# A change to a kernel

A Trainium2 kernel in raw Bass. Each change is traced through the code before it is run; then its result is given, and at the end why.

## The inputs

From the reference program:

~~~python
kernel_name = 'mk_decoder_postln_d1_seqx_r4_5d1401'
~~~

The reference program's inputs, by name, type and shape:

~~~text
x: float32 [32, 112, 256]
ctx_1024: float32 [32, 375, 256]
L0_attn_Wq: float32 [256, 256]
L0_attn_bq: float32 [256]
L0_attn_Wk: float32 [256, 256]
L0_attn_bk: float32 [256]
L0_attn_Wv: float32 [256, 256]
L0_attn_bv: float32 [256]
L0_attn_Wo: float32 [256, 256]
L0_attn_bo: float32 [256]
L0_xattn_in_proj_weight: float32 [768, 256]
L0_xattn_in_proj_bias: float32 [768]
L0_xattn_out_proj_weight: float32 [256, 256]
L0_xattn_out_proj_bias: float32 [256]
L0_xattn_lambda_q1: float32 [8]
L0_xattn_lambda_k1: float32 [8]
L0_xattn_lambda_q2: float32 [8]
L0_xattn_lambda_k2: float32 [8]
L0_ffn_gate_w: float32 [8, 256]
L0_ffn_w1: float32 [8, 1024, 256]
L0_ffn_w2: float32 [8, 256, 1024]
L0_ffn_w3: float32 [8, 1024, 256]
~~~

## The kernel

This version passes the check below. Parts that the changes do not touch are left out, as marked.

~~~python
from contextlib import ExitStack
import concourse.bass as bass
from concourse import mybir
F32 = mybir.dt.float32
F16 = mybir.dt.float16
I32 = mybir.dt.int32
ACT = mybir.ActivationFunctionType
ALU = mybir.AluOpType
AX = mybir.AxisListType
B, T, D = 32, 112, 256
S, SC = 375, 125
H, DH = 16, 16
KD = D // 128
NT = B * T
EXP, FF = 8, 1024
LAMBDA_INIT = 0.2
EPS = 1e-5
VW = DH + 1
VROW = H * VW
# ... lines 20 to 22 left out
WSCALE = 64.0
WCOLS = 2 * KD * FF + FF // 128 * D
CUTS = B // EXP
CUT = WCOLS // CUTS
class Phase:
    def __init__(self, nc, ctx, name):
        self.nc, self.ctx, self.name, self.semaphores = nc, ctx, name, []
    def clear(self):
        self.nc.clear_and_free_semaphores(self.semaphores)
        self.semaphores = []
    def sb(self, name, shape, dt):
        return self.ctx.enter_context(self.nc.sbuf_tensor(f"{self.name}_{name}", shape, dt))
    def ps(self, name, shape, dt=F32):
        return self.ctx.enter_context(self.nc.psum_tensor(f"{self.name}_{name}", shape, dt))
    def sem(self, name):
        self.semaphores.append(self.nc.alloc_semaphore(f"{self.name}_{name}"))
        return self.semaphores[-1]
    def sems(self, name, n):
        return [self.sem(f"{name}{i}") for i in range(n)]
def wait(eng, sem, value):
    if not isinstance(value, int) or value > 0:
        eng.wait_ge(sem, value)
SELF_SCALE = 1.0 / D ** 0.5
# ... lines 46 to 76 left out
def front(nc, a, stack_q, stack_k, cross_q, cross_k, cross_v, x1, ckst, cqst, ident, last_query):
# ... lines 78 to 82 left out
    on = lambda b: 0 <= b < B
    is_px = lambda n: n % 4 == 0
    with ExitStack() as ctx:
        ph = Phase(nc, ctx, "front")
# ... lines 87 to 112 left out
        stats = ph.sb("stats", [T, nb, 6], F32)
        mv = ph.sb("mv", [T, nb, 2], F32)
        small = ph.sb("small", [T, nb, 4], F32)
# ... lines 116 to 140 left out
        recip_ready, stats_ready, mv_ready, x_bias_ready, small_ready, y_ready, y_hi_ready, q_hi_ready = (
# ... lines 142 to 155 left out
        with nc.Block() as block:
            @block.sync
            def _(sp):
# ... lines 159 to 256 left out
            def _(pool):
# ... lines 258 to 302 left out
            def _(act):
# ... lines 304 to 307 left out
                def high_half(n, j):
# ... lines 309 to 313 left out
                    nc.scalar.activation(t_hi[:, s, j, 0:width(n)], bank_proj[k % 2][:, 0:width(n)], ACT.Identity,
                                         bias=bias_t[:, i, m:m + 1]).then_inc(t_hi_ready, 1)
                for c in range(-4, B + 4):
                    n = c + 4
                    for e in range(parts):
# ... lines 319 to 323 left out
                        if on(c):
# ... lines 325 to 327 left out
                            nc.scalar.activation(probs[:, k % 7], bank_score[e % 2][0:T, 0:4 * T], ACT.Exp,
                                                 scale=SELF_SCALE).then_inc(probs_ready, 1)
                        if e == 2 and on(c - 3):
# ... lines 331 to 335 left out
                            nc.scalar.activation(y[:, p], r[:, p], ACT.Identity, scale=small[:, p, 1:2],
                                                 bias=small[:, p, 3:4]).then_inc(y_ready, 1)
# ... lines 338 to 354 left out
                        if e == 2 and on(c - 4):
# ... lines 356 to 358 left out
                            for m in range(KD):
                                nc.scalar.activation(q_hi[:, b % nb, m], bank_of("query")[:, m * T:(m + 1) * T], ACT.Identity,
                                                     bias=bias_t[:, 3, m:m + 1]).then_inc(q_hi_ready, 1)
# ... lines 362 to 365 left out
            def _(dve):
# ... lines 367 to 373 left out
                def evacuate(n, j):
# ... lines 375 to 387 left out
                    if is_px(n):
                        u = n // 4
                        wait(dve, probs_used, parts * (4 * u - 4))
                        rows, out, i = T, val[:, u % 2, tile, 0:VROW], 0
                    else:
                        wait(dve, values_out[s], values_stored(n) - 16)
                        rows, out, i = SC, v[:, s, tile], 1
# ... lines 395 to 446 left out
            def _(pe):
                pe.wait_ge(ident_ready, 5)
                def project(n, j):
# ... lines 450 to 462 left out
                    for at, (kd, wt, xt) in enumerate(terms):
# ... lines 464 to 467 left out
                        else:
                            rows = T if is_px(n) else SC
# ... lines 470 to 505 left out
                def step(c, name):
# ... lines 507 to 509 left out
                    for back in range(at - 2, at - 2 * len(names), -2):
                        before, turn_back = names[back % len(names)], back // len(names)
# ... lines 512 to 563 left out
ROW = D + 4
CAP = NT + 256
BLOCK = 256
BT = BLOCK // 128
LARGE, SMALL = 28, 8
BLOCKS = LARGE + SMALL
LISTED = LARGE + SMALL // 2
FC = FF // 128
DUMMY = EXP * CAP
# ... lines 573 to 577 left out
GROUPS, CHUNKS = UNITS // 4, S // SC
PARTS = GROUPS * CHUNKS
CROSS_SCALE = 1.0 / (DH // 2) ** 0.5
# ... lines 581 to 596 left out
def tiles(j):
    return 1 if IS_SMALL[j] else BT
def tiles_before(j):
    return sum(tiles(i) for i in range(max(j, 0)))
def slot_tiles_before(j, p):
    return sum(tiles(i) for i in range(p, j, 2))
# ... lines 603 to 611 left out
    last = PARTS * (turns - 1) + RANK_AT
# ... lines 613 to 635 left out
def cross(nc, a, cross_k, cross_q, cross_v, x1, w_halves, routed, acc, rows, table_i, table_f, w, kst, qst, ident, first_rows, last_query, before):
# ... lines 637 to 639 left out
    on = lambda b: 0 <= b < B
    pair_w = 4 * T
    with ExitStack() as ctx:
        ph = Phase(nc, ctx, "cross")
# ... lines 644 to 657 left out
        stats = ph.sb("stats", [T, nb, 6], F32)
        mv = ph.sb("mv", [T, nb, 2], F32)
        small = ph.sb("small", [T, nb, 4], F32)
# ... lines 661 to 667 left out
        over = lambda name, *n: ph.sb(name, [T, *n, ROUTE_MOST, EXP], F32)
# ... lines 669 to 691 left out
        done = ph.sb("done", [128, LISTED, EXP], F32)
# ... lines 693 to 711 left out
        consts_loaded, consts_ready, power_ready, stacks_ready, lam_ready, lam_prod_ready = (ph.sem(s) for s in (
            "consts_loaded", "consts_ready", "power_ready", "stacks_ready", "lam_ready", "lam_prod_ready"))
        loaded, val_loaded, x_loaded = (ph.sems(s, nb) for s in ("loaded", "val_loaded", "x_loaded"))
# ... lines 715 to 720 left out
        recip_ready, weight_ready, stats_ready, mv_ready, x_bias_ready, small_ready, y_ready = (
# ... lines 722 to 732 left out
        piece = CUT // pieces
        consts = 7
        loads = 16 * TERMS * 5
        stacks_loaded = lambda b: loads * (b // nb + (0 if b % nb < 2 else 1))
        first, last = -lead - 1, B + 3
# ... lines 738 to 740 left out
        with nc.Block() as block:
            @block.sync
            def _(sp):
# ... lines 744 to 789 left out
            def _(pool):
# ... lines 791 to 825 left out
                def split_weights(b, group, ready):
                    wait(pool, ew_loaded, 16 * (b + 1))
                    wait(pool, ew_stored, 16 * b)
                    for i in range(pieces):
                        cols = slice(i * piece, (i + 1) * piece)
                        n = pieces * b + i + 1
                        pool.tensor_scalar(ew_big[:, cols], ew[:, cols], WSCALE, None, ALU.mult).then_inc(ew_big_ready, 1)
                        wait(pool, ew_big_ready, n)
                        if i == pieces - 1 and on(b + 1):
                            pool.dma_start(ew[:], a["experts"][b + 1]).then_inc(ew_loaded, 16)
# ... lines 836 to 841 left out
                    pool.dma_start(w_halves[b], ew_half[:]).then_inc(ew_stored, 16)
                for c in range(first, last):
                    if on(c):
# ... lines 845 to 847 left out
                        pool.tensor_tensor(x_bias[:, p], x_in[:, p], b_out[:], ALU.add).then_inc(x_bias_ready, 1)
                    if on(c - 1):
                        b = c - 1
                        p = b % nb
                        wait(pool, mv_ready, b + 1)
                        pool.tensor_tensor(small[:, p, 0:1], mv[:, p, 1:2], power[:, 1:2], ALU.add).then_inc(small_ready, 1)
                        wait(pool, small_ready, 4 * b + 1)
                        pool.tensor_tensor(small[:, p, 1:2], small[:, p, 0:1], power[:, 0:1], ALU.pow).then_inc(small_ready, 1)
                        wait(pool, small_ready, 4 * b + 2)
                        pool.tensor_tensor(small[:, p, 2:3], mv[:, p, 0:1], small[:, p, 1:2], ALU.mult).then_inc(small_ready, 1)
                        wait(pool, small_ready, 4 * b + 3)
                        pool.tensor_tensor(small[:, p, 3:4], small[:, p, 2:3], power[:, 2:3], ALU.mult).then_inc(small_ready, 1)
# ... lines 860 to 867 left out
            def _(act):
# ... lines 869 to 872 left out
                def step_read(b, name):
                    p = b % nb
                    wait(act, full[name], b + 1)
                    if name in ("row0", "row1"):
                        h = int(name[-1])
                        wait(act, row_loaded[h][p], 16 * (b // nb))
                        nc.scalar.activation(neg_mx[:, p, h], bank[0:16, 0:T], ACT.Copy, scale=-1.0).then_inc(read[name], 1)
# ... lines 880 to 892 left out
                for c in range(first, last):
                    for e in range(PARTS):
                        if on(c):
# ... lines 896 to 898 left out
                            nc.scalar.activation(probs[:, e % PROBS], bank_score[e % 2][0:SC, 0:4 * T], ACT.Exp,
                                                 scale=CROSS_SCALE).then_inc(probs_ready, 1)
# ... lines 901 to 903 left out
                        if e == NORMALISE_AT and on(c - 1):
# ... lines 905 to 907 left out
                            nc.scalar.activation(rows[:, b, 0:D], r[:, p], ACT.Identity, scale=small[:, p, 1:2],
                                                 bias=small[:, p, 3:4]).then_inc(y_ready, 1)
# ... lines 910 to 916 left out
                        for turn in (1, 2, 3):
# ... lines 918 to 923 left out
                            nc.scalar.activation(ex[:, :, 0:size], gap[:, :, 0:size], ACT.Exp, scale=-1.0).then_inc(ex_ready, 1)
# ... lines 925 to 928 left out
            def _(dve):
                def difference(at):
                    if at == 0:
                        dve.wait_ge(consts_loaded, 16 * consts)
                        for i in range(2):
                            nc.vector.tensor_tensor(lam_prod[:, i], lam_in[:, 2 * i], lam_in[:, 2 * i + 1], ALU.mult).then_inc(lam_prod_ready, 1)
                        dve.wait_ge(lam_prod_ready, 2)
                        for i in range(2):
                            nc.vector.tensor_reduce(lam[:, i:i + 1], lam_prod[:, i], AX.X, ALU.add).then_inc(lam_ready, 1)
# ... lines 938 to 941 left out
                    nc.vector.tensor_scalar(lam[:, 5:6], lam[:, 4:5], LAMBDA_INIT, LAMBDA_INIT - 1.0,
                                            ALU.add, ALU.mult).then_inc(lam_ready, 1)
                    nc.vector.memset(coef[:], 1.0 - LAMBDA_INIT).then_inc(lam_ready, 1)
                    dve.wait_ge(lam_ready, 6)
                    nc.vector.tensor_scalar(coef[:, 1:2], coef[:, 1:2], 1.0 / (1.0 - LAMBDA_INIT), lam[:, 5:6],
                                            ALU.mult, ALU.mult).then_inc(consts_ready, 1)
                    dve.wait_ge(consts_ready, 1)
                def normalise(b, h):
                    p = b % nb
                    name = f"out{h}"
                    us = slice(16 * h, 16 * h + 16)
                    unit = bank[0:T, :].rearrange("p (u w) -> p u w", w=32)
                    wait(dve, full[name], b + 1)
                    nc.vector.reciprocal(recip[:, p, us], unit[:, :, DH]).then_inc(recip_ready, 1)
                    wait(dve, recip_ready, 2 * b + h + 1)
                    branch = lambda a, i: a.rearrange("p (h i) w -> p h i w", i=2)[:, :, i]
                    part = prod[:, p].rearrange("p (h w) -> p h w", w=DH)
                    if h == 1:
                        wait(dve, read["out0"], b + 1)
                    for i, to in enumerate((part, branch(unit, 1)[:, :, 0:DH])):
                        nc.vector.scalar_tensor_tensor(
                            out=to, in0=branch(unit, i)[:, :, 0:DH], scalar=coef[:, i:i + 1],
                            in1=branch(recip[:, p, us][:, :, None].to_broadcast([T, 16, DH]), i),
                            op0=ALU.mult, op1=ALU.mult).then_inc(weight_ready, 1)
                    wait(dve, weight_ready, 2 * (2 * b + h + 1))
                    wait(dve, full["heads"], b - nb + 1)
                    nc.vector.tensor_tensor(heads[:, p, 128 * h:128 * h + 128].rearrange("p (h w) -> p h w", w=DH),
                                            branch(unit, 1)[:, :, 0:DH], part, ALU.add).then_inc(read[name], 1)
                tt, reduce = nc.vector.tensor_tensor, nc.vector.tensor_reduce
                def route(n, at):
# ... lines 972 to 988 left out
                    elif at == 4:
                        after(3)
                        tt(pick[:, 0:size], equal[:, 0:size], of_expert(prio[:]), ALU.mult).then_inc(route_ops, 1)
# ... lines 992 to 997 left out
                    elif at == 7:
                        after(6)
                        nc.vector.scalar_tensor_tensor(out=second[:, 0:size], in0=onehot[:, 0, 0:size], scalar=-BIG, in1=s,
                                                       op0=ALU.mult, op1=ALU.add).then_inc(route_ops, 1)
# ... lines 1002 to 1008 left out
                    elif at == 10:
                        after(9)
                        tt(pick[:, 0:size], equal[:, 0:size], of_expert(prio[:]), ALU.mult).then_inc(route_ops, 1)
# ... lines 1012 to 1017 left out
                    elif at == 13:
                        after(12)
                        tt(both[:, lo:hi], onehot[:, 0, 0:size], onehot[:, 1, 0:size], ALU.add).then_inc(both_ready, 1)
                    elif at == 14:
                        nc.vector.scalar_tensor_tensor(out=absv[:, 0:size], in0=s, scalar=-1.0, in1=s,
                                                       op0=ALU.mult, op1=ALU.max).then_inc(route_ops, 1)
# ... lines 1024 to 1027 left out
                    elif at == 16:
                        after(15)
                        wait(dve, gap_ready, n + 1)
                        nc.vector.scalar_tensor_tensor(out=keep[:, :, 0:size], in0=factor[:, :, 0:size], scalar=JITTER,
                                                       in1=gap[:, :, 0:size], op0=ALU.mult, op1=ALU.is_ge).then_inc(route_ops, 1)
                    elif at == 17:
                        after(16)
                        wait(dve, ex_ready, n + 1)
                        tt(picked[:, :, 0:size], ex[:, :, 0:size], keep[:, :, 0:size], ALU.mult).then_inc(route_ops, 1)
                    elif at == 18:
                        after(17)
                        reduce(den[:, :, 0:size], picked[:, :, 0:size], AX.X, ALU.add).then_inc(route_ops, 1)
                    elif at == 19:
                        after(18)
                        for i in range(2):
                            nc.vector.reciprocal(rows[:, lo:hi, D + 2 + i], den[:, i, 0:size]).then_inc(route_ops, 1)
                    elif at == 20:
                        tt(named[:, 0:size], onehot[:, 0, 0:size], of_expert(expert[:]), ALU.mult).then_inc(route_ops, 1)
                    elif at == 21:
                        after(21)
                        reduce(rows[:, lo:hi, D + 1], named[:, 0:size], AX.X, ALU.add).then_inc(route_ops, 1)
                    elif at == PARTS + 5:
                        wait(dve, rank_full, n + 1)
                        wait(dve, rank_read, n)
                        tt(place[:, 0:size], bank[0:T, 0:size * EXP].rearrange("p (b e) -> p b e", e=EXP),
                           of_expert(base[0:T]), ALU.add).then_inc(route_ops, 1)
                    elif at == PARTS + 6:
                        after(23)
                        tt(base[:], bank[:, 256:256 + EXP], base[:], ALU.add).then_inc(rank_read, 1)
                        for i in range(2):
                            tt(pos[:, i, 0:size], place[:, 0:size], onehot[:, i, 0:size], ALU.mult).then_inc(route_ops, 1)
                    elif at == PARTS + 7:
                        after(25)
                        reduce(slot[:, :, 0:size], pos[:, :, 0:size], AX.X, ALU.add).then_inc(route_ops, 1)
# ... lines 1062 to 1064 left out
                for c in range(first, last):
                    for e in range(PARTS):
                        g, k = divmod(e, CHUNKS)
                        if e == AGGREGATE_AT and on(c - 1):
                            wait(dve, stats_ready, c)
# ... lines 1070 to 1077 left out
                        if e == AGGREGATE_AT and on(c - 1):
                            p = (c - 1) % nb
                            nc.vector.bn_aggr(mv[:, p], stats[:, p]).then_inc(mv_ready, 1)
# ... lines 1081 to 1084 left out
                        if e == READ_AT["proj"][0] and on(c - 1):
# ... lines 1086 to 1090 left out
                            nc.vector.tensor_tensor(r[:, p], bank[0:T, 0:D], x_bias[:, p], ALU.add).then_inc(read["proj"], 1)
                            wait(dve, read["proj"], b + 1)
                            nc.vector.bn_stats(stats[:, p], r[:, p]).then_inc(stats_ready, 1)
# ... lines 1094 to 1153 left out
                for at in range(2):
                    small = lambda a: halves(a)[:, :, at]
# ... lines 1156 to 1159 left out
                then(v.tensor_scalar(tb["wexp"][:], table_f[:, 0], float(EXP - 1), float(CUTS), ALU.min, ALU.mult))
                also(v.tensor_copy(table_i[:, 0], tb["row"][:]))
                then(v.tensor_copy(table_i[:, 1], tb["wexp"][:]))
            @block.tensor
            def _(pe):
                def scores(b, e):
                    g, k = divmod(e, CHUNKS)
                    p = b % nb
                    if e == 0:
                        wait(pe, loaded[p], stacks_loaded(b))
# ... lines 1170 to 1174 left out
                def maxima(b, n):
                    p = b % nb
                    if n == 0:
                        wait(pe, loaded[p], stacks_loaded(b))
# ... lines 1179 to 1200 left out
                def step(c, name):
# ... lines 1202 to 1204 left out
                    for back in range(at - 1, at - 2 * len(names), -1):
                        before, turn_back = names[back % len(names)], back // len(names)
                        of = c + STEP_AT[before][1] + turn_back
                        if on(of):
                            wait(pe, read[before], of + 1)
                            break
                    if name in ("row0", "row1"):
                        h = int(name[-1])
                        wait(pe, max_read, 2 * GROUPS * b + GROUPS * (h + 1))
                        last = nc.tensor.transpose(bank[0:16, 0:T], mx[:, p, 16 * h:16 * h + 16], ident[0:T, 0:T])
                    elif name in ("out0", "out1"):
# ... lines 1216 to 1220 left out
                        for g in range(4):
                            last = nc.tensor.transpose(bank[0:T, 128 * g:128 * g + 128], outs[:, h, g * T:(g + 1) * T], ident[:])
                    elif name == "heads":
                        wait(pe, read["out0"], b + 1)
                        wait(pe, read["out1"], b + 1)
                        for k in range(KD):
                            last = nc.tensor.transpose(bank[:, k * T:(k + 1) * T], heads[:, p, 128 * k:128 * k + 128], ident[0:T, 0:T])
                    elif name == "proj":
                        if b == 0:
                            wait(pe, consts_loaded, 16 * consts)
# ... lines 1231 to 1233 left out
                    elif name == "turn":
                        wait(pe, y_ready, b + 1)
                        for k in range(KD):
                            last = nc.tensor.transpose(bank[:, k * T:(k + 1) * T], rows[:, b, 128 * k:128 * k + 128], ident[0:T, 0:T])
# ... lines 1238 to 1258 left out
                for c in range(first, last):
                    for e in range(PARTS):
# ... lines 1261 to 1265 left out
                        if k == 1:
                            b, before = (c, g - 1) if g else (c - 1, GROUPS - 1)
                            if on(b):
                                weigh(b, before)
                        for name, (at, lag) in STEP_AT.items():
                            if at == e and on(c + lag):
                                step(c, name)
                        n = group_to_rank(c)
# ... lines 1274 to 1280 stand in the diff
        x_hi = ph.sb("x_hi", [128, 2, KD, BLOCK], F16)
        x_lo = ph.sb("x_lo", [128, 2, KD, BLOCK], F16)
        gated = ph.sb("gated", [128, 2, BLOCK], F32)
        hid = ph.sb("hid", [128, 2, BLOCK], F32)
        h_hi = ph.sb("h_hi", [128, 2, FC, BLOCK], F16)
        h_lo = ph.sb("h_lo", [128, 2, FC, BLOCK], F16)
        first = ph.sb("first", [128, 2, BT], F32)
        other = ph.sb("other", [128, 2, BT], F32)
        part1 = ph.sb("part1", [128, 2, BT], F32)
        part2 = ph.sb("part2", [128, 2, BT], F32)
        share = ph.sb("share", [128, 2, BT], F32)
        dest_i = ph.sb("dest_i", [128, 2, BT], I32)
        y = ph.sb("y", [128, 2, BT, D], F32)
        bank_x = ph.ps("bank_x", [128, 512])
        bank_h = [ph.ps(f"bank_h{i}", [128, 512]) for i in range(4)]
        bank_y = [ph.ps(f"bank_y{i}", [128, 512]) for i in range(BT)]
        w_loaded, rows_loaded, y_stored = ph.sems("w_loaded", 3), ph.sems("rows_loaded", 2), ph.sems("y_stored", 2)
        x_turned, x_hi_ready, x_ready, h_full, gated_ready, hid_ready, h_hi_ready, h_ready, y_full, y_ready = (
# ... lines 1299 to 1304 stand in the diff
            return w_slot(j)[:, col // CUT, half, col % CUT:col % CUT + n]
        w13 = lambda j, half, mat, k, f: cols(j, half, (mat * KD + k) * FF + f * 128, 128)
        w2 = lambda j, half, f: cols(j, half, 2 * KD * FF + f * D, D)
        with nc.Block() as block:
            @block.sync
            def _(sp):
                def load_rows(j):
                    p, n = j % 2, 128 * tiles(j)
                    row = sp.value_load(table_i[0:1, 0, j:j + 1], min_val=0, max_val=DUMMY)
                    wait(sp, x_turned, j - 1)
                    wait(sp, meta_done, j - 1)
                    sp.dma_start(rows[:, p, 0:tiles(j)], routed[bass.ds(row, n), :].rearrange("(i p) n -> p i n", p=128)
                                 ).then_inc(rows_loaded[p], 16)
                def load_weights(j):
                    expert = sp.value_load(table_i[0:1, 1, j:j + 1], min_val=0, max_val=CUTS * (EXP - 1))
                    wait(sp, y_full, tiles_before(j - 2))
                    sp.dma_start(w_slot(j).rearrange("p q h n -> p q (h n)"),
                                 weights[bass.ds(expert, CUTS)].rearrange("q p h n -> p q (h n)")).then_inc(w_loaded[j % 3], 16)
                for c in range(-1, BLOCKS):
                    if c >= 0 and on(c + 1):
                        load_rows(c + 1)
                    if c == 0:
# ... lines 1327 to 1345 stand in the diff
                    p, n = j % 2, 128 * tiles(j)
                    wait(act, x_turned, j + 1)
                    wait(act, h_full, FC * (j - 1))
                    nc.scalar.activation(x_hi[:, p, :, 0:n], bank_x[:].rearrange("p (k t) -> p k t", k=KD)[:, :, 0:n],
                                         ACT.Copy).then_inc(x_hi_ready, 1)
                def h_high(j, f):
                    p, n = j % 2, 128 * tiles(j)
# ... lines 1353 to 1362 stand in the diff
                                             scale=1.0 / WSCALE).then_inc(gated_ready, 1)
                        if f:
                            h_high(j, f - 1)
# ... lines 1366 to 1376 stand in the diff
                    p, n = j % 2, 128 * tiles(j)
                    wait(dve, x_hi_ready, j + 1)
                    wait(dve, h_full, FC * (j - 1))
                    nc.vector.tensor_tensor(x_lo[:, p, :, 0:n], bank_x[:].rearrange("p (k t) -> p k t", k=KD)[:, :, 0:n],
                                            x_hi[:, p, :, 0:n], ALU.subtract).then_inc(x_ready, 1)
                def h_low(j, f):
                    p, n = j % 2, 128 * tiles(j)
                    wait(dve, h_hi_ready, FC * j + f + 1)
                    nc.vector.tensor_tensor(h_lo[:, p, f, 0:n], hid[:, f % 2, 0:n], h_hi[:, p, f, 0:n], ALU.subtract).then_inc(h_ready, 1)
                def destinations(j):
                    p, bt = j % 2, tiles(j)
                    col = lambda c: rows[:, p, 0:bt, D + c]
                    wait(dve, rows_loaded[p], 16 * (j // 2 + p))
                    wait(dve, y_stored[p], 16 * slot_tiles_before(j, p))
                    nc.vector.tensor_tensor(first[:, p, 0:bt], col(1), table_f[:, 0, j:j + 1].to_broadcast([128, bt]), ALU.is_equal).then_inc(meta, 1)
                    wait(dve, meta, 4 * j + 1)
                    nc.vector.tensor_scalar(other[:, p, 0:bt], first[:, p, 0:bt], -1.0, 1.0, ALU.mult, ALU.add).then_inc(meta, 1)
                    nc.vector.tensor_tensor(part1[:, p, 0:bt], first[:, p, 0:bt], col(2), ALU.mult).then_inc(meta, 1)
                    wait(dve, meta, 4 * j + 3)
                    nc.vector.tensor_tensor(part2[:, p, 0:bt], other[:, p, 0:bt], col(3), ALU.mult).then_inc(meta, 1)
# ... lines 1397 to 1404 stand in the diff
                    for f in range(FC):
                        wait(dve, gated_ready, FC * j + f + 1)
                        wait(dve, h_ready, FC * j + f - 1)
                        nc.vector.tensor_tensor(hid[:, f % 2, 0:n], bank_h[f % 4][:, BLOCK:BLOCK + n], gated[:, f % 2, 0:n],
# ... lines 1409 to 1419 stand in the diff
                    p = j % 2
                    wait(pe, rows_loaded[p], 16 * (j // 2 + p))
                    wait(pe, x_ready, j)
                    for k in range(KD):
                        for i in range(tiles(j)):
                            last = nc.tensor.transpose(bank_x[:, k * BLOCK + i * 128:k * BLOCK + i * 128 + 128],
                                                       rows[:, p, i, k * 128:(k + 1) * 128], ident[:])
                    last.then_inc(x_turned, 1)
                turn(0)
                for j in range(BLOCKS):
                    p, n = j % 2, 128 * tiles(j)
                    wait(pe, x_ready, j + 1)
                    wait(pe, w_loaded[j % 3], 16 * (j // 3 + (1 if j % 3 else 0)))
                    for f in range(FC):
                        wait(pe, hid_ready, FC * j + f - 3)
                        for mat in range(2):
                            terms = [(k, wh, xt) for k in range(KD) for wh, xt in ((0, x_hi), (1, x_hi), (0, x_lo))]
                            for at, (k, wh, xt) in enumerate(terms):
                                last = nc.tensor.matmul(bank_h[f % 4][:, mat * BLOCK:mat * BLOCK + n], w13(j, wh, mat, k, f),
                                                        xt[:, p, k, 0:n], start=at == 0, stop=at == len(terms) - 1)
                        last.then_inc(h_full, 1)
                        if f == 3 and on(j + 1):
                            turn(j + 1)
                    for f in range(FC):
                        wait(pe, h_ready, FC * j + f + 1)
                        for i in range(tiles(j)):
                            if f == 0 and j:
                                wait(pe, y_ready, tiles_before(j))
                            for at, (ht, wh) in enumerate(((h_hi, 0), (h_hi, 1), (h_lo, 0))):
                                end = f == FC - 1 and at == TERMS - 1
                                last = nc.tensor.matmul(bank_y[i][:, 0:D], ht[:, p, f, i * 128:(i + 1) * 128], w2(j, wh, f),
                                                        start=f == 0 and at == 0, stop=end)
# ... lines 1452 to 1515 stand in the diff
        stack_q = dram("stack_q", [B // CHUNK, 2, D, PX_W], F16)
        stack_k = dram("stack_k", [B // CHUNK, 2, D, PX_W], F16)
        cross_q = dram("cross_q", [2, D, NT], F16)
        cross_k = dram("cross_k", [2, D, B * S], F16)
        cross_v = dram("cross_v", [B * S, VROW], F32)
        x1 = dram("x1", [NT, D], F32)
        w_halves = dram("w_halves", [B, 128, 2, CUT], F16)
        routed = dram("routed", [DUMMY + BLOCK, ROW], F32)
        acc = dram("acc", [NT + BLOCK, D], F32)
        ckst = ctx.enter_context(nc.sbuf_tensor("ckst", [STACK + 1, CROSS_RING, PAIRS, S], F16))
        cqst = ctx.enter_context(nc.sbuf_tensor("cqst", [STACK + 1, CROSS_RING, PAIRS, 4 * T], F16))
        ident = ctx.enter_context(nc.sbuf_tensor("ident", [128, 128], F32))
        table_i = ctx.enter_context(nc.sbuf_tensor("table_i", [128, 2, BLOCKS], I32))
        table_f = ctx.enter_context(nc.sbuf_tensor("table_f", [128, 2, BLOCKS], F32))
        whole = Phase(nc, ctx, "whole")
        last_query = whole.sem("last_query")
        ph = front(nc, a, stack_q, stack_k, cross_q, cross_k, cross_v, x1, ckst, cqst, ident, last_query)
        rows = ctx.enter_context(nc.sbuf_tensor("rows", [T, B, ROW], F32))
# ... lines 1534 to 1541 stand in the diff
def kernel(x, ctx_1024, L0_attn_Wq, L0_attn_bq, L0_attn_Wk, L0_attn_bk, L0_attn_Wv, L0_attn_bv, L0_attn_Wo, L0_attn_bo,
           L0_xattn_in_proj_weight, L0_xattn_in_proj_bias, L0_xattn_out_proj_weight, L0_xattn_out_proj_bias,
           L0_xattn_lambda_q1, L0_xattn_lambda_k1, L0_xattn_lambda_q2, L0_xattn_lambda_k2,
           L0_ffn_gate_w, L0_ffn_w1, L0_ffn_w2, L0_ffn_w3):
# ... lines 1546 to 1557 left out
    x = np.asarray(x).reshape(NT, D)
    arrays = {
# ... lines 1560 to 1573 left out
        "experts": np.concatenate(up + [down], axis=2).reshape(EXP, 128, CUTS, CUT).transpose(0, 2, 1, 3).reshape(
# ... lines 1575 to 1579 left out
    a["out"] = nc.dram_tensor("out_0", (NT, D), F32, kind="ExternalOutput").ap()
# ... lines 1581 to 1583 left out
~~~

## The check

Each version is built for the chip and then run in the instruction-level simulator with its race detector on. The run must end, and the outputs must be finite and agree with the reference within bounds. A version can fail by a data race, a semaphore race, a deadlock, NaN or inf, wrong values, a read of memory that it has not written, or a refusal by the build. The simulator fills memory that was never written with NaN and refuses most reads of bytes that still belong to an earlier tile.

## Change 1, to the kernel above

~~~diff
--- before.py
+++ after.py
@@ -1274,7 +1274,9 @@
                         if e == RANK_AT and n is not None:
                             rank(n)
     return ph
-def experts(nc, routed, weights, w, table_i, table_f, acc, ident, rows, before):
+LATE = BLOCKS - 3
+PIECES, ROWS_OF = 4, NT // 128 // 4
+def experts(nc, routed, weights, w, table_i, table_f, acc, out, ident, rows, before):
     with ExitStack() as ctx:
         ph = Phase(nc, ctx, "experts")
         w_more = ph.sb("w_more", [128, 2, CUTS, 2, CUT], F16)
@@ -1299,6 +1301,26 @@
             ph.sem(n) for n in ("x_turned", "x_hi_ready", "x_ready", "h_full", "gated_ready", "hid_ready",
                                 "h_hi_ready", "h_ready", "y_full", "y_ready"))
         meta, meta2, meta_done = (ph.sem(n) for n in ("meta", "meta2", "meta_done"))
+        late_tiles = tiles_before(BLOCKS) - tiles_before(LATE)
+        r = ph.sb("r", [128, PIECES, ROWS_OF, D], F32)
+        stats = ph.sb("stats", [128, PIECES, ROWS_OF, 6], F32)
+        mv = ph.sb("mv", [128, PIECES, ROWS_OF, 2], F32)
+        var, rstd, shift = (ph.sb(n, [128, PIECES, ROWS_OF], F32) for n in ("var", "rstd", "shift"))
+        consts = ph.sb("consts", [128, 3, ROWS_OF], F32)
+        late_f = ph.sb("late_f", [128, late_tiles], F32)
+        late_i = ph.sb("late_i", [128, late_tiles], I32)
+        late_stats = ph.sb("late_stats", [128, late_tiles, 6], F32)
+        late_mv = ph.sb("late_mv", [128, late_tiles, 2], F32)
+        late_var, late_rstd, late_shift = (ph.sb(n, [128, late_tiles, 1], F32) for n in ("late_var", "late_rstd", "late_shift"))
+        piece_loaded = ph.sems("piece_loaded", PIECES)
+        consts_ready, stats_ready, mv_ready, small, shift_ready, norm_ready, out_stored = (
+            ph.sem(n) for n in ("consts_ready", "stats_ready", "mv_ready", "small", "shift_ready", "norm_ready", "out_stored"))
+        late_clipped, late_named, late_stats_ready, late_mv_ready, late_small, late_shift_ready, late_ready, late_stored = (
+            ph.sem(n) for n in ("late_clipped", "late_named", "late_stats_ready", "late_mv_ready", "late_small",
+                                "late_shift_ready", "late_ready", "late_stored"))
+        late_loaded = ph.sems("late_loaded", late_tiles)
+        late_row = lambda i: y[:, i // BT, i % BT] if i < 2 * BT else rows[:, 0, i - 2 * BT, 0:D]
+        piece = lambda x: x.rearrange("(p c i) n -> c p i n", c=PIECES, i=ROWS_OF)
         on = lambda j: 0 <= j < BLOCKS
         w_slot = lambda j: w_more[:, j % 3 - 1] if j % 3 else w
         def cols(j, half, col, n):
@@ -1327,19 +1349,69 @@
                         load_weights(1)
                     if on(c + 2) and c >= 0:
                         load_weights(c + 2)
+                    if c == LATE:
+                        for p in range(2):
+                            wait(sp, y_stored[p], 16 * slot_tiles_before(LATE, p))
+                        for q in range(PIECES):
+                            sp.dma_start(r[:, q], piece(acc[0:NT, :])[q]).then_inc(piece_loaded[q], 16)
+                for q in range(PIECES):
+                    wait(sp, norm_ready, ROWS_OF * (q + 1))
+                    sp.dma_start(piece(out)[q], r[:, q]).then_inc(out_stored, 16)
+                sp.wait_ge(out_stored, 16 * PIECES)
             @block.gpsimd
             def _(pool):
                 before.clear()
+                for i, v in enumerate((EPS, -0.5, -1.0)):
+                    pool.memset(consts[:, i], v).then_inc(consts_ready, 1)
+                def scale(q):
+                    wait(pool, mv_ready, ROWS_OF * (q + 1))
+                    pool.tensor_tensor(var[:, q], mv[:, q, :, 1], consts[:, 0], ALU.add).then_inc(small, 1)
+                    wait(pool, small, 3 * q + 1)
+                    pool.tensor_tensor(rstd[:, q], var[:, q], consts[:, 1], ALU.pow).then_inc(small, 1)
+                    wait(pool, small, 3 * q + 2)
+                    pool.tensor_tensor(var[:, q], mv[:, q, :, 0], rstd[:, q], ALU.mult).then_inc(small, 1)
+                    wait(pool, small, 3 * q + 3)
+                    pool.tensor_tensor(shift[:, q], var[:, q], consts[:, 2], ALU.mult).then_inc(shift_ready, 1)
+                def scale_late(i):
+                    wait(pool, late_mv_ready, i + 1)
+                    pool.tensor_tensor(late_var[:, i], late_mv[:, i, 1:2], consts[:, 0, 0:1], ALU.add).then_inc(late_small, 1)
+                    wait(pool, late_small, 3 * i + 1)
+                    pool.tensor_tensor(late_rstd[:, i], late_var[:, i], consts[:, 1, 0:1], ALU.pow).then_inc(late_small, 1)
+                    wait(pool, late_small, 3 * i + 2)
+                    pool.tensor_tensor(late_var[:, i], late_mv[:, i, 0:1], late_rstd[:, i], ALU.mult).then_inc(late_small, 1)
+                    wait(pool, late_small, 3 * i + 3)
+                    pool.tensor_tensor(late_shift[:, i], late_var[:, i], consts[:, 2, 0:1], ALU.mult).then_inc(late_shift_ready, 1)
                 for j in range(BLOCKS):
                     p = j % 2
+                    if j == LATE:
+                        pool.wait_ge(consts_ready, 3)
+                        scale(0)
+                        for q in range(PIECES):
+                            pool.wait_ge(piece_loaded[q], 16)
+                    if j == LATE + 1:
+                        scale(1)
+                        scale(2)
                     wait(pool, meta_done, j + 1)
                     wait(pool, y_stored[1 - p], 16 * slot_tiles_before(j, 1 - p))
                     for i in range(tiles(j)):
                         wait(pool, y_ready, tiles_before(j) + i + 1)
                         pool.indirect_dma_start(acc[:, :], bass.IndirectOffsetOnAxis(ap=dest_i[:, p, i:i + 1], axis=0),
                                                 y[:, p, i], None, compute_op=ALU.add).then_inc(y_stored[p], 16)
+                scale(3)
                 for p in range(2):
                     pool.wait_ge(y_stored[p], 16 * slot_tiles_before(BLOCKS, p))
+                pool.wait_ge(late_named, 3)
+                for i in range(late_tiles):
+                    pool.indirect_dma_start(late_row(i), None, acc[:, :],
+                                            bass.IndirectOffsetOnAxis(ap=late_i[:, i:i + 1], axis=0)).then_inc(late_loaded[i], 16)
+                for i in range(late_tiles):
+                    scale_late(i)
+                pool.wait_ge(out_stored, 16 * PIECES)
+                for i in range(late_tiles):
+                    wait(pool, late_ready, i + 1)
+                    pool.indirect_dma_start(out[:, :], bass.IndirectOffsetOnAxis(ap=late_i[:, i:i + 1], axis=0),
+                                            late_row(i), None).then_inc(late_stored, 16)
+                pool.wait_ge(late_stored, 16 * late_tiles)
             @block.scalar
             def _(act):
                 def x_high(j):
@@ -1353,10 +1425,16 @@
                     wait(act, hid_ready, FC * j + f + 1)
                     wait(act, y_full, tiles_before(j - 1))
                     nc.scalar.activation(h_hi[:, p, f, 0:n], hid[:, f % 2, 0:n], ACT.Copy).then_inc(h_hi_ready, 1)
+                def normalise(q, i):
+                    wait(act, shift_ready, q + 1)
+                    nc.scalar.activation(r[:, q, i], r[:, q, i], ACT.Identity, scale=rstd[:, q, i:i + 1],
+                                         bias=shift[:, q, i:i + 1]).then_inc(norm_ready, 1)
                 x_high(0)
                 for j in range(BLOCKS):
                     p, n = j % 2, 128 * tiles(j)
                     for f in range(FC):
+                        if j > LATE and f:
+                            normalise(0 if j == LATE + 1 else 2, f - 1)
                         wait(act, h_full, FC * j + f + 1)
                         wait(act, hid_ready, FC * j + f - 1)
                         nc.scalar.activation(gated[:, f % 2, 0:n], bank_h[f % 4][:, 0:n], ACT.Silu,
@@ -1366,11 +1444,20 @@
                         if f == 4 and on(j + 1):
                             x_high(j + 1)
                     h_high(j, FC - 1)
+                    if j == LATE + 1:
+                        for i in range(ROWS_OF):
+                            normalise(1, i)
                     wait(act, meta_done, j + 1)
                     for i in range(tiles(j)):
                         wait(act, y_full, tiles_before(j) + i + 1)
                         wait(act, y_stored[p], 16 * slot_tiles_before(j, p))
                         nc.scalar.activation(y[:, p, i], bank_y[i][:, 0:D], ACT.Copy, scale=share[:, p, i:i + 1]).then_inc(y_ready, 1)
+                for i in range(ROWS_OF):
+                    normalise(3, i)
+                for i in range(late_tiles):
+                    wait(act, late_shift_ready, i + 1)
+                    nc.scalar.activation(late_row(i), late_row(i), ACT.Identity, scale=late_rstd[:, i],
+                                         bias=late_shift[:, i]).then_inc(late_ready, 1)
             @block.vector
             def _(dve):
                 def x_low(j):
@@ -1397,8 +1484,20 @@
                     wait(dve, meta, 4 * j + 4)
                     nc.vector.tensor_copy(dest_i[:, p, 0:bt], col(0)).then_inc(meta2, 1)
                     nc.vector.tensor_tensor(part1[:, p, 0:bt], part1[:, p, 0:bt], part2[:, p, 0:bt], ALU.add).then_inc(meta2, 1)
+                    if j >= LATE:
+                        name_late(j)
                     wait(dve, meta2, 2 * j + 2)
                     nc.vector.tensor_scalar(share[:, p, 0:bt], part1[:, p, 0:bt], 1.0 / (WSCALE * WSCALE), None, ALU.mult).then_inc(meta_done, 1)
+                def name_late(j):
+                    p, bt, k = j % 2, tiles(j), tiles_before(j) - tiles_before(LATE)
+                    nc.vector.tensor_scalar(late_f[:, k:k + bt], rows[:, p, 0:bt, D], float(NT - 1), None, ALU.min).then_inc(late_clipped, 1)
+                    wait(dve, late_clipped, j - LATE + 1)
+                    nc.vector.tensor_copy(late_i[:, k:k + bt], late_f[:, k:k + bt]).then_inc(late_named, 1)
+                def measure(q, i):
+                    wait(dve, piece_loaded[q], 16)
+                    nc.vector.bn_stats(stats[:, q, i], r[:, q, i]).then_inc(stats_ready, 1)
+                    wait(dve, stats_ready, ROWS_OF * q + i + 1)
+                    nc.vector.bn_aggr(mv[:, q, i], stats[:, q, i]).then_inc(mv_ready, 1)
                 x_low(0)
                 for j in range(BLOCKS):
                     n = 128 * tiles(j)
@@ -1409,11 +1508,21 @@
                                                 ALU.mult).then_inc(hid_ready, 1)
                         if f:
                             h_low(j, f - 1)
+                        if j == LATE + 1 and f:
+                            measure(1, f - 1)
                         if f == 4 and on(j + 1):
                             x_low(j + 1)
                         if f == 5:
                             destinations(j)
                     h_low(j, FC - 1)
+                    if j >= LATE:
+                        for i in range(ROWS_OF):
+                            measure((0, 2, 3)[j - LATE], i)
+                for i in range(late_tiles):
+                    wait(dve, late_loaded[i], 16)
+                    nc.vector.bn_stats(late_stats[:, i], late_row(i)).then_inc(late_stats_ready, 1)
+                    wait(dve, late_stats_ready, i + 1)
+                    nc.vector.bn_aggr(late_mv[:, i], late_stats[:, i]).then_inc(late_mv_ready, 1)
             @block.tensor
             def _(pe):
                 def turn(j):
@@ -1452,64 +1561,6 @@
                                 if end:
                                     last.then_inc(y_full, 1)
     return ph
-def finish(nc, acc, out, before):
-    chunks = 4
-    n = NT // 128 // chunks
-    with ExitStack() as ctx:
-        ph = Phase(nc, ctx, "finish")
-        r = ph.sb("r", [128, chunks, n, D], F32)
-        y = ph.sb("y", [128, chunks, n, D], F32)
-        stats = ph.sb("stats", [128, chunks, n, 6], F32)
-        mv = ph.sb("mv", [128, chunks, n, 2], F32)
-        var = ph.sb("var", [128, chunks, n], F32)
-        rstd = ph.sb("rstd", [128, chunks, n], F32)
-        consts = ph.sb("consts", [128, 3, n], F32)
-        shift = ph.sb("shift", [128, chunks, n], F32)
-        loaded = ph.sems("loaded", chunks)
-        stored, consts_ready, stats_ready, mv_ready, small, shift_ready, out_ready = (
-            ph.sem(s) for s in ("stored", "consts_ready", "stats_ready", "mv_ready", "small", "shift_ready", "out_ready"))
-        chunk = lambda a: a.rearrange("(p c i) n -> c p i n", c=chunks, i=n)
-        with nc.Block() as block:
-            @block.sync
-            def _(sp):
-                for c in range(chunks):
-                    sp.dma_start(r[:, c], chunk(acc[0:NT, :])[c]).then_inc(loaded[c], 16)
-                for c in range(chunks):
-                    sp.wait_ge(out_ready, n * (c + 1))
-                    sp.dma_start(chunk(out)[c], y[:, c]).then_inc(stored, 16)
-                sp.wait_ge(stored, 16 * chunks)
-            @block.gpsimd
-            def _(pool):
-                before.clear()
-                for i, v in enumerate((EPS, -0.5, -1.0)):
-                    pool.memset(consts[:, i], v).then_inc(consts_ready, 1)
-                pool.wait_ge(consts_ready, 3)
-                for c in range(chunks):
-                    pool.wait_ge(mv_ready, n * (c + 1))
-                    pool.tensor_tensor(var[:, c], mv[:, c, :, 1], consts[:, 0], ALU.add).then_inc(small, 1)
-                    pool.wait_ge(small, 3 * c + 1)
-                    pool.tensor_tensor(rstd[:, c], var[:, c], consts[:, 1], ALU.pow).then_inc(small, 1)
-                    pool.wait_ge(small, 3 * c + 2)
-                    pool.tensor_tensor(var[:, c], mv[:, c, :, 0], rstd[:, c], ALU.mult).then_inc(small, 1)
-                    pool.wait_ge(small, 3 * c + 3)
-                    pool.tensor_tensor(shift[:, c], var[:, c], consts[:, 2], ALU.mult).then_inc(shift_ready, 1)
-            @block.vector
-            def _(dve):
-                for c in range(chunks):
-                    dve.wait_ge(loaded[c], 16)
-                    for i in range(n):
-                        nc.vector.bn_stats(stats[:, c, i], r[:, c, i]).then_inc(stats_ready, 1)
-                    dve.wait_ge(stats_ready, n * (c + 1))
-                    for i in range(n):
-                        nc.vector.bn_aggr(mv[:, c, i], stats[:, c, i]).then_inc(mv_ready, 1)
-            @block.scalar
-            def _(act):
-                for c in range(chunks):
-                    act.wait_ge(shift_ready, c + 1)
-                    for i in range(n):
-                        nc.scalar.activation(y[:, c, i], r[:, c, i], ACT.Identity, scale=rstd[:, c, i:i + 1],
-                                             bias=shift[:, c, i:i + 1]).then_inc(out_ready, 1)
-    return ph
 def decoder(nc, a):
     dram = lambda name, shape, dt: nc.dram_tensor(name, shape, dt)
     with ExitStack() as ctx:
@@ -1534,8 +1585,7 @@
         w = ctx.enter_context(nc.sbuf_tensor("w", [128, CUTS, 2, CUT], F16))
         first_rows = ctx.enter_context(nc.sbuf_tensor("first_rows", [128, 2, BT, ROW], F32))
         ph = cross(nc, a, cross_k, cross_q, cross_v, x1, w_halves, routed, acc, rows, table_i, table_f, w, ckst, cqst, ident, first_rows, last_query, ph)
-        ph = experts(nc, routed, w_halves, w, table_i, table_f, acc, ident, first_rows, ph)
-        ph = finish(nc, acc, a["out"], ph)
+        ph = experts(nc, routed, w_halves, w, table_i, table_f, acc, a["out"], ident, first_rows, ph)
         ph.clear()
         whole.clear()
         nc.all_engine_barrier()
~~~

### Trace

1. The hunks in order.
 - Signature: `experts` gains `out`, `LATE = BLOCKS - 3 = 33`, `PIECES = 4` and `ROWS_OF = 28 // 4 = 7`.
 - Allocations: `r`, `stats`, `mv`, small tiles, late tiles, new semaphores, and the lambdas `late_row` and `piece`.
 - SP: at `c == LATE` it loads four pieces of `acc`, and after the loop it stores `r` to `out`.
 - Pool: constants, `scale`, `scale_late`, a gather from `acc` and a scatter to `out`.
 - ACT: `normalise` in place in `r`, then the late tiles.
 - DVE: `name_late`, `measure` and late statistics.
 - `finish` and its call are removed.

2. Are loads of `acc` ordered with the accumulating scatters? SP at c=33 waits `y_stored[p]` for `16 * slot_tiles_before(33, p)`, which covers blocks 0, 2, ..., 32 and 1, 3, ..., 31, all of them full counts. Pool at j=33 runs `pool.wait_ge(piece_loaded[q], 16)` for all q before it scatters block 33. No later increment can fill SP's count, because blocks 33 and 34 scatter only after those loads. The Trainium skill warns that an accumulate's destination must be kept apart from other accesses until its semaphore is full, and both directions are closed here.

3. Can Pool's stall at j=33 lock the pipeline?
 - `scale(0)` waits `mv_ready >= 7`, from `measure(0, i)` at the end of DVE's block 33.
 - DVE block 33 needs `gated_ready` and `h_hi_ready` from ACT. ACT at j=33 has no `normalise`, because `j > LATE` is false.
 - `destinations(33)` and ACT's y copy wait on `y_stored[1]` only for blocks up to 31.
 - `piece_loaded[0]` needs SP at c=33, where `load_rows(34)` and `load_weights(35)` come before the new waits. Those waits need the scatter of block 32, which Pool issued before stalling.
 So the chain ends.

4. Block 34. ACT at f=1 waits `shift_ready >= 1`, met by `scale(0)`. DVE runs `measure(1, f - 1)` for f=1..7, seven calls, so `mv_ready` reaches 14. Pool at j=34 first needs the scatter of 33, whose `y_ready` ACT gave at the end of its j=33. `scale(1)` then gives `shift_ready` 2. ACT's `normalise(1, i)` sits after `h_high(34, 7)`, so DVE can finish `h_low(34, 7)` and `measure(2, i)`, giving 21. `scale(2)` follows and then the scatter of 34. No cycle.

5. Block 35. ACT for f=1..7 runs `normalise(2, f - 1)` on `shift_ready >= 3`, already supplied. `destinations(35)` waits for the scatter of 33. DVE ends with piece 3, and `mv_ready` = 28. Pool scatters 35, runs `scale(3)`, and ACT does piece 3. The DVE order of pieces is 0, 1, 2, 3, so `ROWS_OF * q + i + 1` matches each count. ACT's order is also 0, 1, 2, 3, so SP's `ROWS_OF * (q + 1)` means the right seven rows.

6. Is in-place `r` safe? DVE's reads of a piece finish before `mv_ready`, Pool's `shift_ready` follows, and ACT writes only then. SP reads after `norm_ready`. `rstd` was complete before `shift`, through `small` at `3 * q + 2`. The rewrite of `var` comes after its reader. Pool always waits on its own producers, as the Trainium skill asks.

7. `name_late` reads `rows[:, p, 0:bt, D]`. Can `load_rows(35)` overwrite slot 1 during block 33's read? SP waits `meta_done` at 34. The share operation that raises it follows `wait(dve, late_clipped, j - LATE + 1)`, so the read is complete. Counts 1, 2, 3 match. Between `late_f` and `late_i` that same wait stands. `late_named` gets one increment per block, so Pool's wait of 3 means all three blocks.

8. The late tile map. `IS_SMALL` is left out, so `late_tiles` lies from 3 to 6. Tiles 0..3 use y[0,0], y[0,1], y[1,0], y[1,1]; tiles 4 and 5 use `rows[:, 0, 0..1, 0:D]`. All lie within the shapes. Are they free? Pool waits both `y_stored` totals before gathering, so scatter reads of y are over. Row slot 0 last held block 34. PE's `turn(34)` precedes the matmuls behind block 35's `y_ready`, and DVE's readers precede `late_named` 3. No load reaches slot 0 after j=34.

9. Do stale rows remain in `out`? Every row touched by blocks 33..35 is in `late_i`, with dummy destinations clipped to row 3583. The gather reads final `acc` after every accumulation. Pool waits `out_stored` at 64 before scattering, so the new rows land after the piece stores. Row 3583 is recomputed from its final data, so clipping does no harm to the values.

10. Do the late scatters to `out` collide? Between tiles i and i+1 Pool waits only `late_ready`, not `late_stored`. Clipped padding can name row 3583 in several tiles, and a token routed to two experts may stand in two tiles. The Trainium skill says DMAs through one engine are not ordered and that a repeated row keeps one writer's data. Every writer holds the same bytes: same `acc` row, same operations. So the values cannot differ, but the writes are formally unordered. The passing code also leaves tiles of one block unordered on the whole `acc[:, :]`, though its destinations there seem disjoint. Whether the detector counts equal repeated rows on one queue is not shown, so this stays open as a possible B.

11. Late chain: gather, `late_loaded[i]` with a semaphore per tile, `bn_stats`, `bn_aggr`, `scale_late` with 3i+1..3i+3, then ACT on `late_shift_ready`. ACT reaches it after piece 3; Pool's `out_stored` wait depends on SP and ACT's piece 3, which need only `scale(3)`. No lock. Pool's last wait covers all `late_stored`.

12. Operands. Pool touches only SBUF. Scalar operands `late_rstd[:, i]` and `late_shift[:, i]` are [128, 1]. `late_mv[:, i, 1:2]` and `consts[:, 0, 0:1]` match at [128, 1]. `consts` is memset before `consts_ready` 3, awaited before its first reader. The piece view splits 3584 as 128 x 4 x 7, the same for load and store.

13. Space: `r` adds 28,672 bytes and the rest about 2 KiB. The printed large tiles (`w` and `w_more` 73,728, halves and x about 24.5 KiB, `rows` 33,280, y and row tiles about 8 KiB) leave room, but the sizes of `ckst` and `cqst` rest on constants left out, so the total cannot be formed. The removed `finish` held no wait others needed; `ph.clear()` now clears experts' semaphores after its block.

14. Weighing. No cycle, wrong count or unwritten read was found. The riskiest new access is the load of `acc` beside late accumulations, closed by `pool.wait_ge(piece_loaded[q], 16)`. The remaining doubts are the unordered equal writes to `out` in step 10 and the unseen space total. The forecast is a pass, with a data race as the main alternative.

Verdict before the run: it passes the check (chance of passing: 70 in 100).

### Result

The version failed with a data race.

~~~text
RaceCondition: Single-core race (core 0)
WRITE(out_0) without proper synchronization with prior op WRITE(out_0) that updates experts_late_stored to 48, but this WRITE only waited on experts_late_stored >= 0 since its last clear or decrement (128 increments before that are not counted). Both are SDMA packets (numbered per (queue, engine) ring, over the whole run, in the order their producers registered them): prior is packets on SWDGE queue 0 (qPoolDynamic) engines 0,1,2,3,4,5,6,7,8,9,10,11,12,13,14,15 (#199 on engine 0); current is packets on SWDGE queue 0 (qPoolDynamic) engines 0,1,2,3,4,5,6,7,8,9,10,11,12,13,14,15 (#200 on engine 0 [cut]
Prior Instruction I-25623 :  PL DMACopy out=[dt.float32@out_0_set:[[256, 3584], [1, 256]]] in=[dt.float32@experts_y_set+512:[[1024, 128], [1, 256]], dt.int32@experts_late_i_set+2:[[5, 128], [1, 1]], R[Pool_last_index_25621]] queue=qPoolDynamic mode=Copy oob_is_err=True cce_op=AluOpType.bypass single_packet=False ant_dge_precooked=False  update:S[experts_late_stored]+=16
Current Instruction I-25627 :  PL DMACopy out=[dt.float32@out_0_set:[[256, 3584], [1, 256]]] in=[dt.float32@experts_y_set+768:[[1024, 128], [1, 256]], dt.int32@experts_late_i_set+3:[[5, 128], [1, 1]], R[Pool_last_index_25625]] queue=qPoolDynamic mode=Copy oob_is_err=True cce_op=AluOpType.bypass single_packet=False ant_dge_precooked=False  update:S[experts_late_stored]+=16
~~~

## Trying a fix

Step 10 found this. I-25623 is the third late scatter, raising `experts_late_stored` to 48; I-25627, the fourth, waited on 0 of it. `late_ready` orders only ACT's work. Each scatter needs the full `16 * i` of the earlier ones before writing `out`. The message is cut.

~~~diff
--- before.py
+++ after.py
@@ -1410,4 +1410,5 @@
                 for i in range(late_tiles):
                     wait(pool, late_ready, i + 1)
+                    wait(pool, late_stored, 16 * i)
                     pool.indirect_dma_start(out[:, :], bass.IndirectOffsetOnAxis(ap=late_i[:, i:i + 1], axis=0),
                                             late_row(i), None).then_inc(late_stored, 16)
~~~

Before scatter i exactly i scatters were issued, each adding 16, so a wait for `16 * i` is a full count and can always be met; later increments are ordered after it. The final wait is unchanged and no space is added. The remaining risks are rows repeated inside one scatter, all carrying equal bytes, which no semaphore can order, and a fault this race hid. The late gathers write separate tiles and need no such wait, so a pass is likely. Chance of passing: 88 in 100.

The patched version passed the check.

The run confirms that ordering each late scatter after the earlier ones clears the report, in the simulator only; the patched version was not run on a chip. The fault is cured, because every pair of scatters that can share a row is now ordered. The overlap between late scatters is given up, and the rest of the change stays. The clip in `name_late` can still repeat row 3583 inside one scatter, with equal bytes; no wait can order that.

## Why change 1 failed

The rule is that the same queue does not order two DMA writes; a wait for the earlier one's full completion count does. The Trainium skill's page "DMA: Bandwidth & Descriptors" states it. Before the change, `finish` stored `out` by plain pieces that name different rows, so their order did not matter. By the code, both writers of a row hold equal bytes, so on a chip either order should leave the right row (not run).

The trace in hindsight. Step 10 reached the place and stopped: "Every writer holds the same bytes", then "this stays open as a possible B". Step 14 still forecast a pass, with this doubt left open. The check lists a data race as a failure and makes no exception for equal data. The clip and the single `late_stored` wait after the loop were both printed.

Step 10's comparison with the accumulating scatter pointed the other way. There `dest_i` is not clipped, and `wait(pool, y_stored[1 - p], ...)` separates consecutive blocks; the new loop has neither protection. The patched version adds the wait and leaves the clip.

Step 13's "about 24.5 KiB" is 24,576 bytes, that is 24 KiB, and only with `gated` and `hid` counted in; nothing rested on it.

To carry over. When a change scatters rows by index in several DMAs, look for indices that repeat across them, clipped padding included, and require a completion wait between any two that can name the same row; this check reports the pair even where both write equal bytes.
